# A change to a kernel

A Trainium2 kernel in raw Bass. Each change is traced through the code before it is run; then its result is given, and at the end why.

## The kernel

This version passes the check below. Parts that the changes do not touch are left out, as marked.

~~~python
import numpy as np
import concourse.bass as bass
from concourse import mybir
from concourse.alu_op_type import AluOpType as ALU
ACT = mybir.ActivationFunctionType
F32 = mybir.dt.float32
U32 = mybir.dt.uint32
I32 = mybir.dt.int32
F32R = mybir.dt.float32r
AX = mybir.AxisListType
P = 128
LN_EPS = 1e-5
MASKED = -3.0e38
class SbufMap:
    def __init__(self, nc):
        self.nc = nc
        self.at = -(-nc.sbuf_base // 32) * 32
    def region(self, nbytes):
        start, self.at = self.at, self.at + -(-nbytes // 32) * 32
        assert self.at <= self.nc.sbuf_usable_end, self.at
        return start
    def tensor(self, name, shape, dtype=F32):
        return self.inside([self.region(4 * int(np.prod(shape[1:]))), None], name, shape, dtype)
    def inside(self, cursor, name, shape, dtype=F32):
        nbytes = -(-4 * int(np.prod(shape[1:])) // 32) * 32
        t = self.nc.alloc_sbuf_tensor_at(name, shape, dtype, offset=cursor[0])
        cursor[0] += nbytes
        assert cursor[1] is None or cursor[0] <= cursor[1], name
        return t
def build(nc, x, ctxT, wqT, wkvT, woT, gateT, guT, dnT, sguT, sdnT, out):
    NB, SQ, H = x.shape
    L = ctxT.shape[0]
    C = H // P
    HD = 32
    NH = H // HD
    R = P // HD
    E = guT.shape[0]
    F = dnT.shape[1]
    FS = sdnT.shape[0]
    T = NB * SQ
    TOPK = 2
    NT = (TOPK * T + E * (P - 1)) // P
    BLK = 4
    NBLK = NB // BLK
    W = BLK * SQ
    NX = T // P
    XB = (BLK, NX - BLK)
    X0 = (0, BLK)
    XC = tuple(slice(X0[t] * P, (X0[t] + XB[t]) * P) for t in range(NBLK))
    WX = tuple(n * P for n in XB)
    RING = 2 * P
    assert NX * P == T and NX == 7
    FK = [(k, min(P, F - k)) for k in range(0, F, P)]
    FSK = [(k, min(P, FS - k)) for k in range(0, FS, P)]
    NJ = len(FSK)
    SCALE = float(np.float32(1.0) / np.sqrt(np.float32(HD)))
    assert L == P and NT == 21 and NB == 8 and R == 4
    m = SbufMap(nc)
    GU, DN = C * 2 * F, len(FK) * H
    w_exp_at = m.region(4 * E * (GU + DN))
    w_gu = nc.alloc_sbuf_tensor_at("w_gu", [P, E * GU], F32, offset=w_exp_at)
    w_dn = nc.alloc_sbuf_tensor_at("w_dn", [P, E * DN], F32, offset=w_exp_at + 4 * E * GU)
    shared_at = m.region(4 * 2 * (C * 2 * F + len(FK) * H))
    shared_end = m.at
    xres = m.tensor("xres", [P, NX, H])
    x2T_at = m.region(4 * C * T)
    ident = m.tensor("ident", [P, P])
    small = [m.at, nc.sbuf_usable_end]
    def loaded_and_split(cursor, name, shape):
        at = cursor[0]
        raw = m.inside(cursor, name, shape)
        lo = nc.alloc_sbuf_tensor_at(name + "_lo", shape, F32R, offset=at)
        return raw, (m.inside(cursor, name + "_hi", shape, F32R), lo)
    w_gate, w_gate2 = loaded_and_split(small, "w_gate", [P, C, E])
    sh = [shared_at, shared_end]
# ... lines 76 to 79 left out
    act0_at = small[0]
    for t, cursor in enumerate((small, [act_at, shared_end])):
        act_s[t], act_s2[t] = loaded_and_split(cursor, f"act_s{t}", [P, WX[t]])
        silu_s[t] = m.inside(cursor, f"silu_s{t}", [P, WX[t]])
    sh = [shared_end - 2 * 4 * 2 * H, shared_end]
    sd = [loaded_and_split(sh, f"w_sd{i}", [P, H]) for i in range(2)]
    sd.append(loaded_and_split([sg_end, act_at], "w_sd2", [P, H]))
    SD_BUF = (0, 1, 2, 0, 2, 1)
    w_sd, w_sd2 = zip(*sd)
    lgT = m.inside(small, "lgT", [E, T])
    att = [w_exp_at, shared_at]
    wq_at = att[1] - 2 * 4 * C * H
# ... lines 92 to 94 left out
    ctx, ctx2 = loaded_and_split(att, "ctx", [P, NB, SQ])
    mask = m.inside(att, "mask", [SQ, C, SQ])
    xn = [m.inside(att, f"xn{i}", [P, H]) for i in range(2)]
    xnT = []
    for k, cursor in enumerate((att, [x2T_at, x2T_at + 4 * C * T])):
        xnT.append(tuple(m.inside(cursor, f"xnT{k}_{part}", [P, C, WX[k]], F32R) for part in ("hi", "lo")))
    qT = m.inside(att, "qT", [P, C, T])
    kT = [m.inside(att, f"kT{i}", [P, C, W]) for i in range(NBLK)]
    v_sb = m.inside(att, "v_sb", [SQ, H])
    score_at = [sg_end, shared_end - 2 * 4 * 2 * H]
    RP = 2
    score = [None] * RP + [m.inside(score_at, f"score{r}", [SQ, C, SQ]) for r in range(RP, R)]
    mask_r = m.inside(score_at, "mask_r", [SQ, C, SQ], F32R)
    ident_r = m.inside(score_at, "ident_r", [SQ, SQ], F32R)
    prob = [m.inside(att, f"prob{r}", [SQ, C, SQ]) for r in range(R)]
    probT = [m.inside(att, f"probT{r}", [SQ, C, SQ]) for r in range(R)]
    oT = (nc.alloc_sbuf_tensor_at("oT_hi", [P, C, RING], F32R, offset=act0_at),
          m.inside(score_at, "oT_lo", [P, C, RING], F32R))
    x2T = (nc.alloc_sbuf_tensor_at("x2T_hi", [P, C, T], F32R, offset=x2T_at),
           nc.alloc_sbuf_tensor_at("x2T_lo", [P, C, T], F32R, offset=wq_at))
    keep = [att[0], wq_at]
    keep_from = keep[0]
    XW = H + 8
    x2n = m.inside(keep, "x2n", [P, NX, XW])
    token = x2n[:, :, H:H + 1].bitcast(I32)
    weight = x2n[:, :, H + 1]
    dn_end = [w_exp_at + 4 * (E * GU + (e + 1) * DN) for e in range(E)]
    n_early = sum(end <= keep_from for end in dn_end)
    n_late = sum(end > wq_at for end in dn_end)
    loop = [x2T_at, x2T_at + 4 * C * T]
    pair = lambda cursor, name, shape: tuple(m.inside(cursor, f"{name}_{part}", shape, F32R) for part in ("hi", "lo"))
    xsT = pair(loop, "xsT", [P, C, P])
    silu_e = m.inside(loop, "silu_e", [P, F])
    act_e = m.inside(loop, "act_e", [P, F])
    actT_split = pair(loop, "actT_split", [P, P])
    actT_plain = m.inside(loop, "actT_plain", [P, len(FK) - 1, P])
    y_sb = [m.inside(loop, f"y_sb{i}", [P, H]) for i in range(2)]
    parts = [shared_at, shared_end]
    gu2 = pair(parts, "gu", [P, C, 2 * F])
    dn2 = pair(parts, "dn", [P, H])
    sb = lambda name, shape, dtype=F32: m.inside(small, name, shape, dtype)
    xs_in = sb("xs_in", [P, XW])
    no_row = xs_in
    negmax = sb("negmax", [SQ, R, C])
    rowsum = sb("rowsum", [SQ, R, C])
    rrow = sb("rrow", [SQ, R, C])
    bn1, mv1, var1, rstd1 = (sb(n, [P, NX, k]) for n, k in (("bn1", 6), ("mv1", 2), ("var1", 1), ("rstd1", 1)))
    bn2, mv2, var2, rstd2 = (sb(n, [P, NX, k]) for n, k in (("bn2", 6), ("mv2", 2), ("var2", 1), ("rstd2", 1)))
    minus_half = sb("minus_half", [P, 1])
    sb = lambda name, shape, dtype=F32: m.inside(keep, name, shape, dtype)
    tri = sb("tri", [P, P])
    ones = sb("ones", [P, P])
    down8 = sb("down8", [P, NX, E])
    below = sb("below", [P, E, E])
    thresh = sb("thresh", [P, E, T // P])
    tile_no = sb("tile_no", [1, NT, E])
    rt = lambda name: sb(name, [P, NX, E])
    logit, pexp, prb, eq, cand, oh1, oh2, prb2 = (rt(n) for n in "logit pexp prb eq cand oh1 oh2 prb2".split())
    rv = lambda name: sb(name, [P, NX])
    lmax, lsum, lrec, first1, first2 = (rv(n) for n in "lmax lsum lrec first1 first2".split())
    picked = sb("picked", [P, NX + 1, E])
    before = sb("before", [P, NX + 1, E])
    count = sb("count", [P, E])
    overs = sb("over", [P, E, T // P])
    tiles = sb("tiles", [P, E])
    tilesb = sb("tilesb", [P, E, E])
    base = sb("base", [P, E])
# ... lines 162 to 164 left out
    slot2 = rt("slot2")
    slot_i = m.inside(small, "slot_i", [P, TOPK, NX], U32)
    started = sb("started", [1, NT, E])
    eid_f = sb("eid_f", [1, NT])
    eid = m.inside(small, "eid", [1, NT], I32)
    second_w = m.inside(small, "second_w", [P, NX])
    dest = m.inside(small, "dest", [P, NT, 2], U32)
    bank = [nc.alloc_psum_tensor(f"bank{i}", [P, 512], F32) for i in range(8)]
    S = bank[0:4]
    A, B, CC, D = bank[4:8]
    xs_dram = nc.dram_tensor("xs_dram", [NT * P, XW], F32, kind="Internal")
    def ring_parts(b):
        at = b * SQ % RING
        first = min(SQ, RING - at)
        parts = [(slice(at, at + first), slice(0, first))]
        if first < SQ:
            parts.append((slice(0, SQ - first), slice(first, SQ)))
        return parts
    names = (
        "x0 x0b xrest wq wkv wo wgate ctx0 ctx1 wsg0 wsg1 wsd0 wsd1 wsd2 we we_late "
        "const zt sel zero "
        "ctx_hi ctx_lo wkv_hi wkv_lo wkv_lo2 wq_hi wq_lo wq_lo2 wo_hi wo_lo wg_hi wg_lo wsg_hi wsg_lo wsd_hi wsd_lo "
        "bs1 st1 rs1a rs1b xn T1 xnT_hi xnT_lo Q QT K KT V Vs "
        "pmask S ms mask exp rr prob prob3 PT probT O oT_hi oT_lo "
        "op x1 bs2 st2 rs2a rs2b x2n T2 x2T_hi x2T_lo "
        "lgT lgs lg rt rtc lexp trip rank rk pos scat1 w2 scat2 tok ysum0 dest "
        "sg ssil sact sact_hi sact_lo sdn sres "
        "xin Tx xs_hi xs_lo gu_hi gu_lo dn_hi dn_lo eg esil eact Ta aT_hi aT_lo aT edn_split edn ey yst").split()
    s = {n: nc.alloc_semaphore(f"s_{n}") for n in names}
    with nc.Block() as block:
        @block.sync
        def _(sp):
            tiles_of = lambda dram, n0, n1: dram[n0 * P:n1 * P, :].rearrange("(n p) d -> p n d", p=P)
            x_rows = x.rearrange("b q d -> (b q) d")
            def load_ctx(k):
                at = slice(k * BLK, (k + 1) * BLK)
                sp.dma_start(ctx[:, at, :], ctxT[:, at, 0:SQ]).then_inc(s[f"ctx{k}"], 16)
            load_ctx(0)
            sp.dma_start(xres[:, 0, :], x_rows[0:P, :]).then_inc(s["x0"], 16)
            sp.dma_start(w_kv[:, :], wkvT).then_inc(s["wkv"], 16)
            sp.dma_start(xres[:, 1:BLK, :], tiles_of(x_rows, 1, BLK)).then_inc(s["x0b"], 16)
            sp.dma_start(w_q[:, :, :], wqT.rearrange("(c p) d -> p c d", p=P)).then_inc(s["wq"], 16)
            sp.dma_start(xres[:, BLK:NX, :], tiles_of(x_rows, BLK, NX)).then_inc(s["xrest"], 16)
            load_ctx(1)
            sp.dma_start(w_o[:, :, :], woT.rearrange("(c p) d -> p c d", p=P)).then_inc(s["wo"], 16)
            sp.dma_start(w_gate[:, :, :], gateT).then_inc(s["wgate"], 16)
            def load_sg(j):
                k, w = FSK[j]
                for n in range(2):
                    sp.dma_start(w_sg[j % 2][:, :, n * w:(n + 1) * w], sguT[:, :, n * FS + k:n * FS + k + w])\
                        .then_inc(s[f"wsg{j % 2}"], 16)
            def load_sd(j):
                k, w = FSK[j]
                sp.dma_start(w_sd[SD_BUF[j]][0:w, :], sdnT[k:k + w, :]).then_inc(s[f"wsd{SD_BUF[j]}"], 16)
            for j in range(2):
# ... lines 220 to 225 left out
            def load_gu(e, sem):
                sp.dma_start(w_gu[:, e * GU:(e + 1) * GU], guT[e].rearrange("p c f -> p (c f)")).then_inc(sem, 16)
            def load_dn(e, sem):
                k2 = F // P * P
                at = w_dn[:, e * DN:(e + 1) * DN].rearrange("p (k d) -> p k d", d=H)
                sp.dma_start(at[:, 0:k2 // P, :],
                             dnT[e, 0:k2, :].rearrange("(k p) d -> p k d", p=P)).then_inc(sem, 16)
                sp.dma_start(at[0:F - k2, k2 // P, :], dnT[e, k2:F, :]).then_inc(sem, 16)
            sp.wait_ge(s["op"], NX)
            def next_sg(j):
                sp.wait_ge(s["sg"], NBLK * (j - 1))
                load_sg(j)
            def next_sd(j):
                if j >= 3:
                    sp.wait_ge(s["sdn"], NX * (SD_BUF.index(SD_BUF[j]) + 1))
                load_sd(j)
            def load_x(i):
                sp.dma_start(xs_in[:, 0:H], xs_dram[bass.ds(i * P, P), 0:H]).then_inc(s["xin"], 16)
            for e in range(0, 2):
                load_gu(e, s["we"])
# ... lines 246 to 266 left out
            sp.dma_start(dest[:, :, :], xs_dram[:, H:H + 2].bitcast(U32).rearrange("(n p) o -> p n o", p=P),
                         allow_slow_non_contiguous=True).then_inc(s["dest"], 16)
            sp.wait_ge(s["sg"], NBLK * NJ)
            for e in range(E - n_late, E):
                load_dn(e, s["we_late"])
            sp.wait_ge(s["Tx"], 1)
            load_x(1)
            def start_sum(n0, n1):
                sp.dma_start(tiles_of(out, n0, n1), xres[:, n0:n1, :]).then_inc(s["ysum0"], 16)
            sp.wait_ge(s["sres"], NX * NJ - XB[1] + 1)
            start_sum(0, BLK + 1)
            sp.wait_ge(s["Tx"], 2)
            load_x(2)
            sp.wait_ge(s["sres"], NX * NJ)
            start_sum(BLK + 1, NX)
            with sp.Fori(3, NT) as i:
                sp.wait_ge(s["Tx"], i)
                load_x(i)
            sp.wait_ge(s["yst"], 16 * NT)
            sp.wait_ge(s["ysum0"], 16 * 3)
        @block.gpsimd
        def _(pool):
            cnt = [0]
            def own(ins):
                cnt[0] += 1
                ins.then_inc(s["sel"], 1)
                pool.wait_ge(s["sel"], cnt[0])
            own(pool.memset(ident[:, :], 0.0))
            pool.affine_select(out=ident[:, :], in_=ident[:, :], compare_op=ALU.not_equal, fill=1.0, base=0,
                               pattern=[[-1, P]], channel_multiplier=1).then_inc(s["const"], 1)
            pool.memset(minus_half[:, :], -0.5).then_inc(s["const"], 1)
# ... lines 298 to 304 left out
            def normalised(b, r):
                pool.wait_ge(s["rr"], R * b + r + 1)
                pool.tensor_tensor(prob[r][:, :, :], prob[r][:, :, :],
                                   rrow[:, r, :].unsqueeze(2).to_broadcast([SQ, C, SQ]), ALU.mult)\
                    .then_inc(s["prob3"], 1)
            def rstd(n, stats, var, rs, mv, own_sem, done):
                pool.wait_ge(s[stats], n + 1)
                pool.tensor_scalar(var[:, n, :], mv[:, n, 1:2], LN_EPS, 1.0, ALU.add, ALU.mult).then_inc(s[own_sem], 1)
                pool.wait_ge(s[own_sem], n + 1)
                pool.tensor_tensor(rs[:, n, :], var[:, n, :], minus_half[:, :], ALU.pow).then_inc(s[done], 1)
# ... lines 315 to 358 left out
            def scatter(k, sem):
                for n in range(NX):
                    pool.indirect_dma_start(
                        out=xs_dram[:, :], out_offset=bass.IndirectOffsetOnAxis(ap=slot_i[:, k, n:n + 1], axis=0),
                        in_=x2n[:, n, :], in_offset=None).then_inc(s[sem], 16)
# ... lines 364 to 370 left out
            for i in range(NT):
                pool.wait_ge(s["ey"], i + 1)
                if i >= 1:
                    pool.wait_ge(s["yst"], 16 * i)
                pool.indirect_dma_start(
                    out=out[:, :], out_offset=bass.IndirectOffsetOnAxis(ap=dest[:, i, 0:1], axis=0),
                    in_=y_sb[i % 2][:, :], in_offset=None, compute_op=ALU.add).then_inc(s["yst"], 16)
        @block.tensor
        def _(pe):
            def transposes(dst, src):
                for c in range(C):
                    ins = pe.transpose(dst[:, c * P:(c + 1) * P], src[:, c * P:(c + 1) * P], ident[:, :])
                return ins
            def product(dst, terms, start=True, stop=True, first=0, last=None):
                passes = [(a[i], b[j]) for a, b in terms for i, j in ((1, 0), (0, 1), (0, 0))]
                for n, (a, b) in list(enumerate(passes))[first:last]:
                    ins = pe.matmul(dst, a, b, start=start and n == 0, stop=stop and n == len(passes) - 1)
                return ins
            def both(pair, *at):
                return tuple(t[at] for t in pair)
            every = slice(None)
            def t1(n, bank_):
                pe.wait_ge(s["xn"], n + 1)
                transposes(bank_, xn[n % 2]).then_inc(s["T1"], 1)
            def q_proj(k, j, bank_):
                product(bank_[:, 0:WX[k]], [(both(w_q2, every, c, slice(j * P, (j + 1) * P)), both(xnT[k], every, c, every))
                                        for c in range(C)]).then_inc(s["Q"], 1)
            def k_proj(k, j, bank_):
                product(bank_[:, 0:W], [(both(w_kv2, every, slice(j * P, (j + 1) * P)),
                                         both(ctx2, every, slice(k * BLK, (k + 1) * BLK), every))]).then_inc(s["K"], 1)
            def v_proj(n):
                product(A[0:SQ, :], [(both(ctx2, every, n, every), both(w_kv2, every, slice(H, 2 * H)))])\
                    .then_inc(s["V"], 1)
            def out_proj(n, first, last):
                pe.wait_ge(s["oT_hi"], n + 2)
                pe.wait_ge(s["oT_lo"], n + 2)
                at = n * P % RING
                ins = product(D[:, :], [(both(oT, every, c, slice(at, at + P)), both(w_o2, every, c, every))
                                        for c in range(C)], first=first, last=last)
                if last == 3 * C:
                    ins.then_inc(s["op"], 1)
            def t2(n):
                pe.wait_ge(s["x2n"], n + 1)
                transposes(B, x2n[:, n, :]).then_inc(s["T2"], 1)
# ... lines 415 to 445 left out
            def keep_busy(banks, times):
                with pe.Fori(0, times):
                    for b in banks:
                        pe.transpose(b[:, 0:P], ident[:, :], ident[:, :])
# ... lines 450 to 477 left out
            def fill(j):
                q_proj(1, j, D)
                k_proj(1, j, CC)
            def fill_next(b):
                pe.wait_ge(s["QT"], C + b + 1)
                pe.wait_ge(s["KT"], C + b + 1)
                if b >= 1:
                    pe.wait_ge(s["oT_hi"], b)
                    pe.wait_ge(s["oT_lo"], b)
                fill(b + 1)
            for b in range(NB):
# ... lines 489 to 500 left out
                for r in range(R):
                    if r == 2 and b == 0:
                        fill_next(0)
                    if r == 1 and b >= 2:
                        pe.wait_ge(s["QT"], C * NBLK if b >= C - 1 else C + b + 2)
                        if b >= 3:
                            pe.wait_ge(s["x1"], b - 2)
# ... lines 508 to 524 left out
                    for c in range(C):
                        ins = pe.transpose((A, B)[r % 2][0:SQ, c * SQ:(c + 1) * SQ], prob[r][:, c, :],
                                           ident[0:SQ, 0:SQ])
                    ins.then_inc(s["PT"], 1)
                if b >= 2:
                    out_proj(b - 2, 9, 3 * C)
                pe.wait_ge(s["KT"], C * NBLK if b >= C - 1 else C + b + 2)
                for h in range(NH):
                    r, c = h % R, h // R
                    if c == 0:
                        pe.wait_ge(s["probT"], R * b + r + 1)
                    ins = pe.matmul(CC[HD * r:HD * (r + 1), c * SQ:(c + 1) * SQ], v_sb[:, h * HD:(h + 1) * HD],
                                    probT[r][:, c, :], start=True, stop=True)
                ins.then_inc(s["O"], 1)
                if b + 1 < NB:
# ... lines 540 to 544 left out
            def t_x(i):
                pe.wait_ge(s["xin"], 16 * i + 16)
                for c in range(C):
                    ins = pe.transpose(S[2][:, c * P:(c + 1) * P], xs_in[:, c * P:(c + 1) * P], ident[:, :])
                ins.then_inc(s["Tx"], 1)
            out_bank = (B, CC, D, A)
            def shared_down(j, t):
# ... lines 552 to 556 left out
                for i in range(XB[t]):
                    if t > 0:
                        pe.wait_ge(s["sres"], NX * j + i + 1)
                    elif j > 0:
                        pe.wait_ge(s["sres"], NX * (j - 1) + i + 1 + (BLK if i < XB[1] else 0))
                    if i == BLK - 1 and j == 0:
                        pe.wait_ge(s["rt"], 1)
                    if i == BLK - 1 and j == 1:
                        pe.wait_ge(s["rk"], 2)
                    product(out_bank[i][:, :], [(both(act_s2[t], slice(0, w), slice(i * P, (i + 1) * P)),
                                                 both(w_sd2[SD_BUF[j]], slice(0, w), every))]).then_inc(s["sdn"], 1)
            def logits(t):
                product((CC, D)[t][0:E, 0:WX[t]], [(both(w_gate2, every, c, every), both(x2T, every, c, XC[t]))
                                                   for c in range(C)]).then_inc(s["lgT"], 1)
            pe.wait_ge(s["oT_lo"], NB)
# ... lines 572 to 585 left out
            for n in range(NX):
                ins = pe.transpose(A[:, n * E:(n + 1) * E], lgT[:, n * P:(n + 1) * P], ident[0:E, 0:E])
            ins.then_inc(s["lg"], 1)
            shared_down(0, 0)
# ... lines 590 to 593 left out
            pe.wait_ge(s["sres"], BLK)
            pe.matmul(A[:, 0:NX * E], tri[:, :], picked[:, 0:NX, :], start=True, stop=False)
            pe.matmul(A[:, 0:NX * E], ones[:, :], before[:, 0:NX, :], start=False, stop=True).then_inc(s["rank"], 1)
            pe.matmul(A[:, NX * E:(NX + 1) * E], ones[:, :], before[:, NX, :], start=True, stop=True)\
                .then_inc(s["rank"], 1)
            shared_down(1, 0)
            shared_gu(2, 1)
            shared_down(1, 1)
            for j in range(3, NJ):
                shared_gu(j, 0)
                shared_down(j - 1, 0)
                shared_gu(j, 1)
                shared_down(j - 1, 1)
            shared_down(NJ - 1, 0)
            pe.wait_ge(s["sact"], NBLK * NJ)
            t_x(0)
            shared_down(NJ - 1, 1)
            def gate_up(i, chunks=range(C)):
                pe.wait_ge(s["xs_hi"], i + 1)
                pe.wait_ge(s["xs_lo"], i + 1)
                for c in chunks:
                    pe.wait_ge(s["gu_hi"], C * i + c + 1)
                    pe.wait_ge(s["gu_lo"], C * i + c + 1)
                    for n, (x_, w_) in enumerate(((0, 1), (0, 0), (1, 0))):
                        for dst, f0 in ((S[0], 0), (S[1], F)):
                            ins = pe.matmul(dst[:, 0:F], xsT[x_][:, c, :], gu2[w_][:, c, f0:f0 + F],
                                            start=c == 0 and n == 0, stop=c == C - 1 and n == 2)
                    ins.then_inc(s["eg"], 1)
            def expert(i):
                return pe.value_load(eid[0:1, bass.ds(i, 1)], min_val=0, max_val=E - 1)
            def down(i, e):
                pe.wait_ge(s["aT_hi"], i + 1)
                pe.wait_ge(s["aT_lo"], i + 1)
                pe.wait_ge(s["dn_hi"], i + 1)
                pe.wait_ge(s["dn_lo"], i + 1)
                product(A[:, :], [(both(actT_split, every, every), both(dn2, every, every))], stop=False).then_inc(s["edn_split"], 1)
                pe.wait_ge(s["aT"], i + 1)
                for k, (_, w) in list(enumerate(FK))[1:]:
                    ins = pe.matmul(A[:, :], actT_plain[0:w, k - 1, :], w_dn[0:w, bass.ds(e * DN + k * H, H)],
                                    start=False, stop=k == len(FK) - 1)
                ins.then_inc(s["edn"], 1)
            def t_act(i):
                pe.wait_ge(s["eact"], i + 1)
                for k, (f0, w) in enumerate(FK):
                    ins = pe.transpose((S[3] if k == 0 else B)[0:w, k * P:(k + 1) * P], act_e[:, f0:f0 + w], ident[:, :])
                ins.then_inc(s["Ta"], 1)
            gate_up(0)
            t_x(1)
            pe.wait_ge(s["sres"], NX * NJ - XB[1] + 1)
            t_act(0)
            gate_up(1)
            t_x(2)
            pe.wait_ge(s["pos"], 3)
            pe.wait_ge(s["we"], 16 * (3 * E - 2 * n_late))
            pe.wait_ge(s["we_late"], 16 * 2 * n_late)
            down(0, expert(0))
            t_act(1)
            with pe.Fori(2, NT - 1) as i:
                e = expert(i - 1)
                gate_up(i)
                t_x(i + 1)
                pe.wait_ge(s["ey"], i - 1)
                down(i - 1, e)
                t_act(i)
            e_last = [expert(i) for i in (NT - 2, NT - 1)]
            gate_up(NT - 1, range(1))
            pe.wait_ge(s["ey"], NT - 2)
            down(NT - 2, e_last[0])
            gate_up(NT - 1, range(1, C))
            t_act(NT - 1)
            pe.wait_ge(s["ey"], NT - 1)
            down(NT - 1, e_last[1])
        @block.scalar
        def _(act):
            def copy_out(dst, src, sem):
                act.activation(dst, src, ACT.Copy).then_inc(s[sem], 1)
            def as_chunks(b, w=SQ, p=P):
                return b[0:p, 0:C * w].rearrange("p (c q) -> p c q", c=C)
            def hi(dst, src, sem):
                copy_out(dst, src, sem)
            def put_xnT(n, bank_):
                act.wait_ge(s["T1"], n + 1)
                at = n % BLK * P
                hi(xnT[n // BLK][0][:, :, at:at + P], as_chunks(bank_, P), "xnT_hi")
            def put_qT(k, j, bank_):
                act.wait_ge(s["Q"], C * k + j + 1)
                act.activation(qT[:, j, XC[k]], bank_[:, 0:WX[k]], ACT.Copy, scale=SCALE).then_inc(s["QT"], 1)
            def put_kT(k, j, bank_):
                act.wait_ge(s["K"], C * k + j + 1)
                copy_out(kT[k][:, j, :], bank_[:, 0:W], "KT")
            def put_v(n):
                act.wait_ge(s["V"], n + 1)
                copy_out(v_sb[:, :], A[0:SQ, :], "Vs")
            def put_x2T(n):
                act.wait_ge(s["T2"], n + 1)
                hi(x2T[0][:, :, n * P:(n + 1) * P], as_chunks(B, P), "x2T_hi")
            def sg_hi(j):
                act.wait_ge(s[f"wsg{j % 2}"], 32 * (j // 2 + 1))
                w2 = 2 * FSK[j][1]
                hi(w_sg2[j % 2][0][:, :, 0:w2], w_sg[j % 2][:, :, 0:w2], "wsg_hi")
            def sd_hi(j):
                act.wait_ge(s[f"wsd{SD_BUF[j]}"], 16 * SD_BUF[0:j + 1].count(SD_BUF[j]))
                w = FSK[j][1]
                hi(w_sd2[SD_BUF[j]][0][0:w, :], w_sd[SD_BUF[j]][0:w, :], "wsd_hi")
            def exps(b, r):
                act.wait_ge(s["mask"], R * b + r + 1)
                if b >= 1:
                    act.wait_ge(s["PT"], R * (b - 1) + r + 1)
                for c in range(C):
                    src = S[r][0:SQ, c * SQ:(c + 1) * SQ] if r < RP else score[r][:, c, :]
                    ins = act.activation(prob[r][:, c, :], src, ACT.Exp, bias=negmax[:, r, c:c + 1],
                                         accum_out=rowsum[:, r, c:c + 1])
                ins.then_inc(s["exp"], 1)
            def put_pT(b, r):
                act.wait_ge(s["PT"], R * b + r + 1)
                copy_out(probT[r][:, :, :], as_chunks((A, B)[r % 2], p=SQ), "probT")
            def put_oT(b):
                parts = ring_parts(b)
                for n, (to, of) in enumerate(parts):
                    ins = act.activation(oT[0][:, :, to], as_chunks(CC)[:, :, of], ACT.Copy)
                ins.then_inc(s["oT_hi"], 1)
            def ctx_hi(k):
                act.wait_ge(s[f"ctx{k}"], 16)
                at = slice(k * BLK, (k + 1) * BLK)
                hi(ctx2[0][:, at, :], ctx[:, at, :], "ctx_hi")
            ctx_hi(0)
            act.wait_ge(s["wkv"], 16)
            hi(w_kv2[0][:, :], w_kv[:, :], "wkv_hi")
            put_xnT(0, S[0])
            put_kT(0, 0, bank[4])
            act.wait_ge(s["wq"], 16)
            for j in range(1, C):
                if j <= 2:
                    at = slice((2 - j) * C // 2, (3 - j) * C // 2)
                    hi(w_q2[0][:, at, :], w_q[:, at, :], "wq_hi")
                put_kT(0, j, bank[4 + j])
                put_xnT(j, S[j])
# ... lines 731 to 740 left out
            for b in range(NB):
# ... lines 742 to 746 left out
                if b == 2:
                    act.wait_ge(s["wgate"], 16)
                    hi(w_gate2[0][:, :, :], w_gate[:, :, :], "wg_hi")
                put_pT(b, 0)
                if b == 0:
# ... lines 752 to 754 left out
                if b == 0:
                    put_qT(1, 1, D)
                    put_kT(1, 1, CC)
                for r in range(2 if b == 0 else 1, R):
                    put_pT(b, r)
                if b + 1 < NB:
# ... lines 761 to 773 left out
            def shared_silu(j, t):
                w = FSK[j][1]
                act.wait_ge(s["sg"], NBLK * j + t + 1)
                act.activation(silu_s[t][0:w, :], S[2 * t][0:w, 0:WX[t]], ACT.Silu).then_inc(s["ssil"], 1)
            def shared_hi(j, t):
                w = FSK[j][1]
                n = NBLK * j + t
                if j >= 1:
                    act.wait_ge(s["sdn"], NX * (j - 1) + X0[t] + XB[t])
                act.wait_ge(s["sact"], n + 1)
                hi(act_s2[t][0][0:w, :], act_s[t][0:w, :], "sact_hi")
            def put_logits(t):
                act.wait_ge(s["lgT"], t + 1)
                copy_out(lgT[:, XC[t]], (CC, D)[t][0:E, 0:WX[t]], "lgs")
# ... lines 788 to 798 left out
            act.activation(pexp[:, :, :], logit[:, :, :], ACT.Exp).then_inc(s["lexp"], 1)
            shared_hi(1, 0)
            shared_silu(1, 1)
            shared_hi(1, 1)
            sg_hi(3)
            sd_hi(2)
            for j in range(2, NJ):
                shared_silu(j, 0)
                shared_hi(j, 0)
                shared_silu(j, 1)
                shared_hi(j, 1)
                if j + 2 < NJ:
                    sg_hi(j + 2)
                if j + 1 < NJ:
                    sd_hi(j + 1)
            def xs_hi(i):
                act.wait_ge(s["Tx"], i + 1)
                hi(xsT[0][:, :, :], as_chunks(S[2], w=P), "xs_hi")
            def expert(i):
                return act.value_load(eid[0:1, i:i + 1], min_val=0, max_val=E - 1)
            def gu_hi(e, i, c, first=False):
                if not first:
                    act.wait_ge(s["eg"], C * (i - 1) + c + 1)
                hi(gu2[0][:, c, :], w_gu[:, bass.ds(e * GU + c * 2 * F, 2 * F)], "gu_hi")
            def dn_hi(e, i):
                if i >= 1:
                    act.wait_ge(s["edn_split"], i)
                hi(dn2[0][:, :], w_dn[:, bass.ds(e * DN, H)], "dn_hi")
            def silu(i):
                act.wait_ge(s["eg"], C * (i + 1))
                act.activation(silu_e[:, :], S[0][:, 0:F], ACT.Silu).then_inc(s["esil"], 1)
            def put_y(i):
                act.wait_ge(s["edn"], i + 1)
                if i >= 2:
                    act.wait_ge(s["yst"], 16 * (i - 1))
                act.activation(y_sb[i % 2][:, :], A[:, :], ACT.Copy, scale=dest[:, i, 1:2].bitcast(F32))\
                    .then_inc(s["ey"], 1)
            def put_actT(i):
                act.wait_ge(s["Ta"], i + 1)
                hi(actT_split[0][:, :], S[3][:, 0:P], "aT_hi")
                w = FK[-1][1]
                act.activation(actT_plain[:, 0, :], B[:, P:2 * P], ACT.Copy)
                act.activation(actT_plain[0:w, 1, :], B[0:w, 2 * P:3 * P], ACT.Copy).then_inc(s["aT"], 1)
            act.wait_ge(s["pos"], 3)
            act.wait_ge(s["we"], 16 * (3 * E - 2 * n_late))
            xs_hi(0)
            e = expert(0)
            for c in range(C):
                gu_hi(e, 0, c, first=True)
            act.wait_ge(s["sdn"], NX * NJ)
            act.wait_ge(s["we_late"], 16 * 2 * n_late)
            act.wait_ge(s["dest"], 16)
            for i in range(NT):
                if i + 1 < NT:
                    e_next = expert(i + 1)
                    for c in range(C - 1):
                        gu_hi(e_next, i + 1, c)
                if i == NT - 1:
                    put_y(i - 1)
                silu(i)
                if i + 1 < NT:
                    xs_hi(i + 1)
                    gu_hi(e_next, i + 1, C - 1)
                dn_hi(e, i)
                if i == NT - 2:
                    put_actT(i)
                if 1 <= i < NT - 1:
                    put_y(i - 1)
                if i != NT - 2:
                    put_actT(i)
                e = e_next
            put_y(NT - 1)
        @block.vector
        def _(dve):
            def stats(n, bn, mv, own_sem, done):
                dve.bn_stats(bn[:, n, :], xres[:, n, :]).then_inc(s[own_sem], 1)
                dve.wait_ge(s[own_sem], n + 1)
                dve.bn_aggr(mv[:, n, :], bn[:, n, :]).then_inc(s[done], 1)
            def apply(n, dst, mv, rs, ready, done):
                dve.wait_ge(s[ready], n + 1)
                dve.tensor_scalar(dst, xres[:, n, :], mv[:, n, 0:1], rs[:, n, :],
                                  ALU.subtract, ALU.mult).then_inc(s[done], 1)
            def lo(parts, src, hi_sem, value, sem, at):
                dve.wait_ge(s[hi_sem], value)
                hi_, lo_ = (t[at] for t in parts)
                dve.tensor_tensor(lo_, src, hi_.bitcast(F32), ALU.subtract).then_inc(s[sem], 1)
            def as_chunks(b, w=SQ):
                return b[:, 0:C * w].rearrange("p (c q) -> p c q", c=C)
            def stats1(n):
                stats(n, bn1, mv1, "bs1", "st1")
            def apply1(n):
                if n >= 2:
                    dve.wait_ge(s["T1"], n - 1)
                apply(n, xn[n % 2][:, :], mv1, rstd1, "rs1b", "xn")
            def xnT_lo(n, bank_):
                at = n % BLK * P
                lo(xnT[n // BLK], as_chunks(bank_, P), "xnT_hi", n + 1, "xnT_lo", (slice(None), slice(None), slice(at, at + P)))
            def add_attention(n):
                dve.wait_ge(s["op"], n + 1)
                dve.tensor_tensor(xres[:, n, :], xres[:, n, :], D[:, :], ALU.add).then_inc(s["x1"], 1)
                dve.wait_ge(s["x1"], n + 1)
                stats(n, bn2, mv2, "bs2", "st2")
            def apply2(n):
                apply(n, x2n[:, n, 0:H], mv2, rstd2, "rs2b", "x2n")
            def x2T_lo(n):
                lo(x2T, as_chunks(B, P), "x2T_hi", n + 1, "x2T_lo", (slice(None), slice(None), slice(n * P, (n + 1) * P)))
            def sg_lo(j):
                at = (slice(None), slice(None), slice(0, 2 * FSK[j][1]))
                lo(w_sg2[j % 2], w_sg[j % 2][at], "wsg_hi", j + 1, "wsg_lo", at)
            def sd_lo(j):
                at = (slice(0, FSK[j][1]), slice(None))
                lo(w_sd2[SD_BUF[j]], w_sd[SD_BUF[j]][at], "wsd_hi", j + 1, "wsd_lo", at)
            def masked(b, r):
                dve.wait_ge(s["S"], R * b + r + 1)
                scores = S[r][0:SQ, 0:C * SQ].rearrange("p (c k) -> p c k", c=C)
                if r >= RP:
                    dve.tensor_tensor(score[r][:, :, :], scores, mask[:, :, :], ALU.add).then_inc(s["ms"], 1)
                    dve.wait_ge(s["ms"], (R - RP) * b + r - RP + 1)
                    scores = score[r][:, :, :]
                dve.tensor_reduce(negmax[:, r, :], scores, AX.X, ALU.max, negate=True).then_inc(s["mask"], 1)
            def normalised(b, r):
                dve.wait_ge(s["exp"], R * b + r + 1)
                dve.reciprocal(rrow[:, r, :], rowsum[:, r, :]).then_inc(s["rr"], 1)
                if r >= RP:
                    return
                dve.wait_ge(s["rr"], R * b + r + 1)
                dve.tensor_tensor(prob[r][:, :, :], prob[r][:, :, :],
                                  rrow[:, r, :].unsqueeze(2).to_broadcast([SQ, C, SQ]), ALU.mult)\
                   .then_inc(s["prob"], 1)
            whole = slice(None)
            def oT_lo(b):
                dve.wait_ge(s["oT_hi"], b + 1)
                for to, of in ring_parts(b):
                    ins = dve.tensor_tensor(oT[1][:, :, to], as_chunks(CC)[:, :, of], oT[0][:, :, to].bitcast(F32), ALU.subtract)
                ins.then_inc(s["oT_lo"], 1)
            dve.wait_ge(s["x0"], 16)
            stats1(0)
            def ctx_lo(k):
                dve.wait_ge(s[f"ctx{k}"], 16)
                at = slice(k * BLK, (k + 1) * BLK)
                lo(ctx2, ctx[:, at, :], "ctx_hi", k + 1, "ctx_lo", (whole, at, whole))
            ctx_lo(0)
            apply1(0)
            dve.wait_ge(s["wkv"], 16)
            keys = slice(0, H)
            lo(w_kv2, w_kv[:, keys], "wkv_hi", 1, "wkv_lo", (whole, keys))
            dve.wait_ge(s["x0b"], 16)
            stats1(1)
# ... lines 947 to 954 left out
            half = slice(0, C // 2)
            lo(w_q2, w_q[:, half, :], "wq_hi", 2, "wq_lo", (whole, half, whole))
            for n in range(2, BLK):
                xnT_lo(n, S[n])
            dve.wait_ge(s["const"], 3)
            dve.tensor_copy(ident_r[:, :], ident[0:SQ, 0:SQ]).then_inc(s["pmask"], 1)
            dve.tensor_copy(mask_r[:, :, :], mask[:, :, :]).then_inc(s["pmask"], 1)
            ctx_lo(1)
# ... lines 963 to 1003 left out
            def shared_act(j, t):
                k, w = FSK[j]
                n = NBLK * j + t
                dve.wait_ge(s["ssil"], n + 1)
                if j >= 1:
                    dve.wait_ge(s["sdn"], NX * (j - 1) + X0[t] + XB[t])
                up = S[2 * t + 1][0:w, 0:WX[t]] if 2 * w > P else S[2 * t][w:2 * w, 0:WX[t]]
                dve.tensor_tensor(act_s[t][0:w, :], up, silu_s[t][0:w, :], ALU.mult).then_inc(s["sact"], 1)
                lo(act_s2[t], act_s[t][0:w, :], "sact_hi", n + 1, "sact_lo", (slice(0, w), whole))
            def add_shared(j, t, first=0, last=None):
                for i in range(XB[t])[first:last]:
                    n = X0[t] + i
                    dve.wait_ge(s["sdn"], NX * j + n + 1)
                    dve.tensor_tensor(xres[:, n, :], xres[:, n, :], (B, CC, D, A)[i][:, :], ALU.add)\
                       .then_inc(s["sres"], 1)
            cnt = [0]
            def link(ins):
                cnt[0] += 1
                ins.then_inc(s["rtc"], 1)
                dve.wait_ge(s["rtc"], cnt[0])
            def over_e(v):
                return v.unsqueeze(2).to_broadcast([P, NX, E])
            def pick(p, top, first, oh):
                link(dve.tensor_reduce(top, p[:, :, :], AX.X, ALU.max))
                link(dve.tensor_tensor(eq[:, :, :], p[:, :, :], over_e(top), ALU.is_equal))
                link(dve.tensor_tensor(cand[:, :, :], eq[:, :, :], down8[:, :, :], ALU.mult))
                link(dve.tensor_reduce(first[:, :], cand[:, :, :], AX.X, ALU.max))
                link(dve.tensor_tensor(oh[:, :, :], down8[:, :, :], over_e(first[:, :]), ALU.is_equal))
# ... lines 1032 to 1071 left out
            link(dve.scalar_tensor_tensor(out=slot[:, :, :], in0=base[:, :].unsqueeze(1).to_broadcast([P, NX, E]),
                                          scalar=float(P), in1=rank[:, :, :],
                                          op0=ALU.mult, op1=ALU.add))
            link(dve.tensor_tensor(slot1[:, :, :], slot[:, :, :], oh1[:, :, :], ALU.mult))
            link(dve.tensor_tensor(slot2[:, :, :], slot[:, :, :], oh2[:, :, :], ALU.mult))
            with nc.allow_low_precision(reason="slots are whole numbers under 2^24, exact in both types"):
                dve.tensor_reduce(slot_i[:, 0, :], slot1[:, :, :], AX.X, ALU.add).then_inc(s["pos"], 1)
                dve.tensor_reduce(slot_i[:, 1, :], slot2[:, :, :], AX.X, ALU.add).then_inc(s["pos"], 1)
            link(dve.tensor_tensor(started[:, :, :], tile_no[:, :, :], base[0:1, :].unsqueeze(1).to_broadcast([1, NT, E]),
                                   ALU.is_ge))
            link(dve.tensor_reduce(eid_f[:, :], started[:, :, :], AX.X, ALU.add))
            dve.tensor_scalar(eid[:, :], eid_f[:, :], -1.0, None, ALU.add).then_inc(s["pos"], 1)
            for j in range(2, NJ):
                for t in range(NBLK):
                    add_shared(j - 1, t)
                    shared_act(j, t)
                if j + 2 < NJ:
                    sg_lo(j + 2)
                if j + 1 < NJ:
                    sd_lo(j + 1)
            add_shared(NJ - 1, 0)
            def xs_lo(i):
                lo(xsT, as_chunks(S[2], P), "xs_hi", i + 1, "xs_lo", (whole, whole, whole))
            def expert(i):
                return dve.value_load(eid[0:1, i:i + 1], min_val=0, max_val=E - 1)
            def gu_lo(e, i, c):
                lo(gu2, w_gu[:, bass.ds(e * GU + c * 2 * F, 2 * F)], "gu_hi", C * i + c + 1, "gu_lo", (whole, c, whole))
            def dn_lo(e, i):
                lo(dn2, w_dn[:, bass.ds(e * DN, H)], "dn_hi", i + 1, "dn_lo", (whole, whole))
            def expert_act(i):
                dve.wait_ge(s["esil"], i + 1)
                dve.tensor_tensor(act_e[:, :], S[1][:, 0:F], silu_e[:, :], ALU.mult).then_inc(s["eact"], 1)
            def aT_lo(i):
                lo(actT_split, S[3][:, 0:P], "aT_hi", i + 1, "aT_lo", (whole, whole))
            xs_lo(0)
            e = expert(0)
            for c in range(C - 1):
                gu_lo(e, 0, c)
            add_shared(NJ - 1, 1, 0, 1)
            gu_lo(e, 0, C - 1)
            for i in range(NT):
                if i + 1 < NT:
                    e_next = expert(i + 1)
                    for c in range(2):
                        gu_lo(e_next, i + 1, c)
                expert_act(i)
                if i + 1 < NT:
                    xs_lo(i + 1)
                    for c in range(2, C):
                        gu_lo(e_next, i + 1, c)
                dn_lo(e, i)
                aT_lo(i)
                if i == 0:
                    add_shared(NJ - 1, 1, 1)
                e = e_next
def kernel(x, ctx_512, L0_xattn_Wq, L0_xattn_Wkv_expand, L0_xattn_Wout, L0_ffn_gate_weight,
           L0_ffn_gate_up_weights, L0_ffn_down_weights, L0_ffn_shared_gate_up, L0_ffn_shared_down):
    import concourse.bacc as bacc
    from concourse.bass_utils import run_bass_kernel_spmd
    def by_rows(w):
        t = np.swapaxes(np.asarray(w), -1, -2)
        t = t.reshape(*t.shape[:-2], t.shape[-2] // P, P, t.shape[-1])
        return np.swapaxes(t, -3, -2)
    arrays = {
        "x": x,
        "ctxT": np.asarray(ctx_512).transpose(2, 0, 1),
        "wqT": np.asarray(L0_xattn_Wq).T,
        "wkvT": np.asarray(L0_xattn_Wkv_expand).T,
        "woT": np.asarray(L0_xattn_Wout).T,
        "gateT": by_rows(L0_ffn_gate_weight),
        "guT": by_rows(L0_ffn_gate_up_weights),
        "dnT": np.swapaxes(np.asarray(L0_ffn_down_weights), 1, 2),
        "sguT": by_rows(L0_ffn_shared_gate_up),
        "sdnT": np.asarray(L0_ffn_shared_down).T,
    }
    arrays = {n: np.ascontiguousarray(a) for n, a in arrays.items()}
    nc = bacc.Bacc("TRN2", target_bir_lowering=False, num_devices=1, dynamic_dma_scratch_size=8192)
    args = [nc.dram_tensor(n, a.shape, F32, kind="ExternalInput").ap() for n, a in arrays.items()]
    tokens, width = x.shape[0] * x.shape[1], x.shape[2]
    out = nc.dram_tensor("out", [tokens + P, width], F32, kind="ExternalOutput").ap()
# ... lines 1152 to 1155 left out
~~~

## The check

Each version is built for the chip and then run in the instruction-level simulator with its race detector on. The run must end, and the outputs must be finite and agree with the reference within bounds. A version can fail by a data race, a semaphore race, a deadlock, NaN or inf, wrong values, a read of memory that it has not written, or a refusal by the build. The simulator fills memory that was never written with NaN and refuses most reads of bytes that still belong to an earlier tile.

## Change 1, to the kernel above

~~~diff
--- before.py
+++ after.py
@@ -126,12 +126,13 @@
     xsT = pair(loop, "xsT", [P, C, P])
     silu_e = m.inside(loop, "silu_e", [P, F])
     act_e = m.inside(loop, "act_e", [P, F])
-    actT_split = pair(loop, "actT_split", [P, P])
-    actT_plain = m.inside(loop, "actT_plain", [P, len(FK) - 1, P])
+    NS = 2
+    actT_split = pair(loop, "actT_split", [P, NS, P])
+    actT_plain = m.inside(loop, "actT_plain", [P, P])
     y_sb = [m.inside(loop, f"y_sb{i}", [P, H]) for i in range(2)]
     parts = [shared_at, shared_end]
     gu2 = pair(parts, "gu", [P, C, 2 * F])
-    dn2 = pair(parts, "dn", [P, H])
+    dn2 = pair(parts, "dn", [P, NS, H])
     sb = lambda name, shape, dtype=F32: m.inside(small, name, shape, dtype)
     xs_in = sb("xs_in", [P, XW])
     no_row = xs_in
@@ -189,7 +190,7 @@
         "op x1 bs2 st2 rs2a rs2b x2n T2 x2T_hi x2T_lo "
         "lgT lgs lg rt rtc lexp trip rank rk pos scat1 w2 scat2 tok ysum0 dest "
         "sg ssil sact sact_hi sact_lo sdn sres "
-        "xin Tx xs_hi xs_lo gu_hi gu_lo dn_hi dn_lo eg esil eact Ta aT_hi aT_lo aT edn_split edn ey yst").split()
+        "xin Tx xs_hi xs_lo gu_hi gu_lo dn_hi0 dn_hi1 dn_lo eg esil eact Ta aT_hi aT_lo aT edn_split edn ey yst").split()
     s = {n: nc.alloc_semaphore(f"s_{n}") for n in names}
     with nc.Block() as block:
         @block.sync
@@ -624,18 +625,21 @@
             def down(i, e):
                 pe.wait_ge(s["aT_hi"], i + 1)
                 pe.wait_ge(s["aT_lo"], i + 1)
-                pe.wait_ge(s["dn_hi"], i + 1)
-                pe.wait_ge(s["dn_lo"], i + 1)
-                product(A[:, :], [(both(actT_split, every, every), both(dn2, every, every))], stop=False).then_inc(s["edn_split"], 1)
                 pe.wait_ge(s["aT"], i + 1)
-                for k, (_, w) in list(enumerate(FK))[1:]:
-                    ins = pe.matmul(A[:, :], actT_plain[0:w, k - 1, :], w_dn[0:w, bass.ds(e * DN + k * H, H)],
-                                    start=False, stop=k == len(FK) - 1)
+                w = FK[-1][1]
+                pe.matmul(A[:, :], actT_plain[0:w, :], w_dn[0:w, bass.ds(e * DN + NS * H, H)], start=True, stop=False)
+                for k in range(NS):
+                    pe.wait_ge(s[f"dn_hi{k}"], i + 1)
+                    pe.wait_ge(s["dn_lo"], NS * i + k + 1)
+                    ins = product(A[:, :], [(both(actT_split, every, k, every), both(dn2, every, k, every))],
+                                  start=False, stop=k == NS - 1)
+                    if k == 0:
+                        ins.then_inc(s["edn_split"], 1)
                 ins.then_inc(s["edn"], 1)
             def t_act(i):
                 pe.wait_ge(s["eact"], i + 1)
                 for k, (f0, w) in enumerate(FK):
-                    ins = pe.transpose((S[3] if k == 0 else B)[0:w, k * P:(k + 1) * P], act_e[:, f0:f0 + w], ident[:, :])
+                    ins = pe.transpose((S[3] if k < NS else B)[0:w, k * P:(k + 1) * P], act_e[:, f0:f0 + w], ident[:, :])
                 ins.then_inc(s["Ta"], 1)
             gate_up(0)
             t_x(1)
@@ -823,7 +827,11 @@
             def dn_hi(e, i):
                 if i >= 1:
                     act.wait_ge(s["edn_split"], i)
-                hi(dn2[0][:, :], w_dn[:, bass.ds(e * DN, H)], "dn_hi")
+                hi(dn2[0][:, 0, :], w_dn[:, bass.ds(e * DN, H)], "dn_hi0")
+            def dn_hi1(e, i):
+                if i >= 1:
+                    act.wait_ge(s["edn"], i)
+                hi(dn2[0][:, 1, :], w_dn[:, bass.ds(e * DN + H, H)], "dn_hi1")
             def silu(i):
                 act.wait_ge(s["eg"], C * (i + 1))
                 act.activation(silu_e[:, :], S[0][:, 0:F], ACT.Silu).then_inc(s["esil"], 1)
@@ -835,10 +843,9 @@
                     .then_inc(s["ey"], 1)
             def put_actT(i):
                 act.wait_ge(s["Ta"], i + 1)
-                hi(actT_split[0][:, :], S[3][:, 0:P], "aT_hi")
+                hi(actT_split[0][:, :, :], S[3][:, 0:NS * P].rearrange("p (k t) -> p k t", t=P), "aT_hi")
                 w = FK[-1][1]
-                act.activation(actT_plain[:, 0, :], B[:, P:2 * P], ACT.Copy)
-                act.activation(actT_plain[0:w, 1, :], B[0:w, 2 * P:3 * P], ACT.Copy).then_inc(s["aT"], 1)
+                act.activation(actT_plain[0:w, :], B[0:w, 2 * P:3 * P], ACT.Copy).then_inc(s["aT"], 1)
             act.wait_ge(s["pos"], 3)
             act.wait_ge(s["we"], 16 * (3 * E - 2 * n_late))
             xs_hi(0)
@@ -864,6 +871,7 @@
                     put_actT(i)
                 if 1 <= i < NT - 1:
                     put_y(i - 1)
+                dn_hi1(e, i)
                 if i != NT - 2:
                     put_actT(i)
                 e = e_next
@@ -1096,13 +1104,14 @@
                 return dve.value_load(eid[0:1, i:i + 1], min_val=0, max_val=E - 1)
             def gu_lo(e, i, c):
                 lo(gu2, w_gu[:, bass.ds(e * GU + c * 2 * F, 2 * F)], "gu_hi", C * i + c + 1, "gu_lo", (whole, c, whole))
-            def dn_lo(e, i):
-                lo(dn2, w_dn[:, bass.ds(e * DN, H)], "dn_hi", i + 1, "dn_lo", (whole, whole))
+            def dn_lo(e, i, k):
+                lo(dn2, w_dn[:, bass.ds(e * DN + k * H, H)], f"dn_hi{k}", i + 1, "dn_lo", (whole, k, whole))
             def expert_act(i):
                 dve.wait_ge(s["esil"], i + 1)
                 dve.tensor_tensor(act_e[:, :], S[1][:, 0:F], silu_e[:, :], ALU.mult).then_inc(s["eact"], 1)
             def aT_lo(i):
-                lo(actT_split, S[3][:, 0:P], "aT_hi", i + 1, "aT_lo", (whole, whole))
+                lo(actT_split, S[3][:, 0:NS * P].rearrange("p (k t) -> p k t", t=P), "aT_hi", i + 1, "aT_lo",
+                   (whole, whole, whole))
             xs_lo(0)
             e = expert(0)
             for c in range(C - 1):
@@ -1119,7 +1128,8 @@
                     xs_lo(i + 1)
                     for c in range(2, C):
                         gu_lo(e_next, i + 1, c)
-                dn_lo(e, i)
+                for k in range(NS):
+                    dn_lo(e, i, k)
                 aT_lo(i)
                 if i == 0:
                     add_shared(NJ - 1, 1, 1)
~~~

### Trace

1. The hunks in order.
 - Hunk 1: `NS = 2`; `actT_split` becomes [P, 2, P] twice, `actT_plain` [P, P], `dn2` [P, 2, H] twice. Later buffers in `loop` move.
 - Hunk 2: semaphore `dn_hi` becomes `dn_hi0` and `dn_hi1`.
 - Hunk 3 (PE): `down` waits for `aT` early, opens bank A with the plain chunk, then adds two split chunks. `t_act` sends k = 0, 1 to S[3] and k = 2 to B.
 - Hunk 4 (ACT): `dn_hi` writes slot 0; new `dn_hi1` writes slot 1 after `edn` >= i.
 - Hunk 5: `put_actT` copies 256 columns of S[3] and one block of B.
 - Hunk 6: `dn_hi1(e, i)` sits after `put_y(i - 1)`.
 - Hunks 7 and 8 (DVE): `dn_lo` takes k; `aT_lo` covers both blocks.

2. Chunk count. The old `put_actT` wrote plain blocks 0 and 1, and `actT_plain` had `len(FK) - 1` blocks, so FK has 3 entries and 256 < F <= 384. The new code handles k = 0, 1 as full 128-row chunks and k = 2 with `w = FK[-1][1]`. Its weights are at `e * DN + NS * H`, the old k = 2 offset. Every chunk is used once.

3. Space in `loop`. T = 896 and C = 4 give 14336 bytes. xsT takes 4096, silu_e and act_e at most 1536 each, actT_split 2 x 1024 = 2048, actT_plain 512, and y_sb 2 x 2048 = 4096 with H = 512. The total is at most 13824 bytes, so it fits with 512 left.

4. Space and aliasing in `parts`. The region has 8·C·2F bytes for gu and 24H for dn. `dn2` now takes 16H, so it fits, from shared_end - 24H to shared_end - 8H. The old `dn2` stopped at shared_end - 16H, exactly where `sh = [shared_end - 2 * 4 * 2 * H, shared_end]` begins. Thus `dn_lo` now lies over `w_sd0`, both its raw/lo and hi halves. Can a write land while `w_sd0` is live?

5. `SD_BUF = (0, 1, 2, 0, 2, 1)` makes j = 3 the last user of buffer 0. The first write of `dn2[1]` is `dn_lo(e, 0, 0)`, which waits for `dn_hi0` >= 1. ACT raises that only after `act.wait_ge(s["sdn"], NX * NJ)`, so all 42 shared products have completed. Those products needed `wsd_hi`, `wsd_lo` and the loads. The overlay is therefore ordered after all uses. Slot 1 of hi stays inside the old `dn2` range and is also written after that `sdn` wait.

6. Other moved buffers. The `loop` region held x2T_hi. `t_x(0)` follows the shared gate/up calls in program order and `sact` >= NBLK * NJ, and ACT enters the expert loop behind it. The shifts of `actT_plain` and `y_sb` touch nothing live.

7. Slot 0 of `dn2` across tiles. `dn_hi(e, i)` waits for `edn_split` >= i. That is incremented by the last matmul of the k = 0 product of `down(i - 1)`, which itself waited for `dn_lo` >= 2(i - 1) + 1. Both PE's reads and DVE's read of the hi part are behind it. `dn_lo(i, 0)` follows through `dn_hi0`.

8. Slot 1. Is the same true when k = 1 is read after `edn_split`? `dn_hi1` does not use that semaphore; it has `act.wait_ge(s["edn"], i)`, raised by the final k = 1 matmul. `dn_lo(i, 1)` waits for `dn_hi1` >= i + 1, so its write also follows.

9. `dn_lo` values. DVE increments once per k in order: i = 0 gives 1, 2; i = 10 gives 21, 22; i = 20 gives 41, 42. PE waits for `NS * i + k + 1`, the same numbers. Each `dn_hi{k}` reaches i + 1 once per tile. Every one has a single incrementing engine, and no printed use of the old name remains.

10. `actT_split` slot 1 is read after `edn_split`, so can `put_actT(i)` overwrite it early? `put_actT` waits for `Ta` >= i + 1. PE issues `down(i - 1)` before `t_act(i)`, at the tail too: `down(NT - 2)`, then `t_act(NT - 1)`. The Trainium skill's TensorE page says matmuls complete in program order, so `Ta` covers all reads of `down(i - 1)`, the plain ones included. `aT_lo` waits for `aT_hi`.

11. PSUM. `t_act(i)` overwrites S[3] and B after `down(i - 1)` waited for `aT_hi`, `aT_lo` and `aT`, so all readers of both banks are finished. ACT and DVE reads of S[3] are separated by `aT_hi`. S[3] uses 256 of 512 columns. B gets columns 256:384, rows 0:w, and exactly that part is read. For tile 0, `sres` >= NX * NJ - XB[1] + 1 frees B before `t_act(0)`.

12. Bank A. The plain matmul has `start=True` and writes all 128 output partitions and 512 columns: `actT_plain[0:w, :]` has P columns. The Trainium skill's PSUM page says the first matmul must clear the bits and the rest accumulate. Both products pass `start=False`, and only k = 1 passes stop. The first write waits behind `ey` >= i for i >= 1, so `put_y(i - 1)` has read A. For `down(0)`, A's last shared output was consumed before the `sres` wait. Dropping only lo·lo for one more chunk keeps the precision style already used for chunk 0.

13. Deadlock, first trips. ACT at i = 0: `dn_hi1` has no wait, then `put_actT(0)` needs `Ta` 1, given before `gate_up(1)`. DVE then passes `dn_lo(0, 1)` and `aT_lo(0)`, and finishes `add_shared(..., 1, 1)`, which frees `start_sum` in sync. At i = 1, `put_y(0)` and `dn_hi1(1)` need `edn` 1; `down(0)` needs tile 0 operands and `gate_up(1)`, whose inputs came at i = 0.

14. Middle, i = 10: `dn_hi1(10)` needs `edn` 10, from `down(9)`. It needs `ey` >= 9, given by `put_y(8)` in ACT trip 9, plus aT and dn parts of tile 9. DVE may stall in `dn_lo(10, 1)`, but everything `down(9)` needs from DVE was issued before. No cycle.

15. Tail. At i = 19, `put_actT(19)` needs `Ta` 20, after `down(18)`; then `put_y(18)` and `dn_hi1(19)` need `edn` 19, present. At i = 20, `put_y(19)` needs `down(19)`, which needs gu chunk 0 of tile 20 (done), `ey` 19 (done), and `dn_lo` 40 and `aT_lo` 20, both fed by ACT trip 19. Then `silu(20)`, `dn_hi1(20)` with `edn` 20, `put_actT(20)` and `down(20)` follow. It ends.

16. Operands. The new DVE subtraction takes one PSUM source and one SBUF source for `aT_lo`, and two SBUF sources at partition 0 for `dn_lo`. The 3-D views match [P, 2, 128]. `w_dn` loads are covered by the `we` and `we_late` totals that ACT waits for before the first `dn_hi`. Lines left out in `kernel` and `shared_down` do not touch the changed names as far as printed.

17. No fault was found. The riskiest new access is slot 1 of `dn2`, read after `edn_split` and partly laid over `w_sd0`. It is closed by `act.wait_ge(s["edn"], i)` and, for the overlay, by `act.wait_ge(s["sdn"], NX * NJ)`. The forecast is a pass.

Verdict before the run: it passes the check (chance of passing: 92 in 100).

### Result

The version passed the check. It also gave the right result on a Trainium2 chip.

## Why change 1 passed

A near version deadlocked:

~~~text
DeadlockException: Deadlock detected!
simulate(): machine quiescent with 5 timeline(s) still parked — deadlock:
  The program has branches, so an instruction said to be still to come may never run.
  Core 0: DVE is stuck at I-6169 (FusedRegOps, just before kernel.py:887): s_dn_hi1 (Sem203) is 0 and must be >= 1. Nothing found on this core adds to it.
  Core 0: SP is stuck at I-261 (DMACopy, kernel.py:276): s_sres (Sem195) is 40 and must be >= 42. DVE I-4783 (TensorTensor, kernel.py:1020) would add 1, but comes 3 instructions after I-6169, where DVE is stuck; 1 more instruction would add to it.
[cut]
~~~

From that version to this one:

~~~diff
--- before.py
+++ after.py
@@ -829,4 +829,8 @@
                     act.wait_ge(s["edn_split"], i)
                 hi(dn2[0][:, 0, :], w_dn[:, bass.ds(e * DN, H)], "dn_hi0")
+            def dn_hi1(e, i):
+                if i >= 1:
+                    act.wait_ge(s["edn"], i)
+                hi(dn2[0][:, 1, :], w_dn[:, bass.ds(e * DN + H, H)], "dn_hi1")
             def silu(i):
                 act.wait_ge(s["eg"], C * (i + 1))
@@ -868,4 +872,5 @@
                 if 1 <= i < NT - 1:
                     put_y(i - 1)
+                dn_hi1(e, i)
                 if i != NT - 2:
                     put_actT(i)
~~~

The new chunk k = 1 lives in slot 1 of `dn2`, and two engines wait for its high part: DVE in `dn_lo(e, i, 1)` and PE in `pe.wait_ge(s[f"dn_hi{k}"], i + 1)`. Only ACT's `dn_hi1(e, i)` raises that semaphore, and it does so once per tile. The near version lacks both the function and the call. Its run shows DVE parked with s_dn_hi1 at 0, needing 1, and "Nothing found on this core adds to it". SP then waits for s_sres 42 at 40, because `add_shared(NJ - 1, 1, 1)` stands behind that DVE wait.

Presence alone is not enough. The call's wait, `act.wait_ge(s["edn"], i)`, follows the last k = 1 matmul of tile i - 1, so slot 1 is free to be rewritten. It closes no cycle, because `down(i - 1)` uses operands issued before it. Even at i = NT - 2, `put_actT(i)` stands ahead, and `edn` 19 comes from `down(18)`, which precedes `t_act(19)`.

The low half now covers `w_sd0`. ACT's `act.wait_ge(s["sdn"], NX * NJ)`, 42 products, precedes the first `dn_hi0`. These rules come from the code; the message confirms the missing increment.

The trace in hindsight. The forecast was right. Steps 8 and 9 decide it: slot 1 is guarded by `edn`, and each `dn_hi{k}` reaches i + 1 once per tile. Steps 13 to 15 then show that the added ACT wait closes no cycle. Recounted: `loop` uses at most 13824 of 14336 bytes (`F` is not printed); `dn_lo` reaches 42 at i = 20; `sres` must be 40 before `t_act(0)`, and bank A's last shared sum is number 39. The result settles the doubts about the `w_sd0` overlay and the tail order, and the chip run also gave the right result. Step 16 leans in part on left-out lines, saying they do not touch the changed names "as far as printed".

To carry over. When one operand's semaphore is split in two for an added chunk, find for each new name the instruction that increments it once per trip. Then check that this instruction's own wait covers the last reader of its slot and depends only on work issued before it.
